# Startup of the conditional-layer recurrence: building the per-batch layer in PSUM, the first recurrence step, and the hand-offs among PE, ACT and DVE in the first half block

A Trainium2 kernel in raw Bass, reviewed for correctness before it was run.

## The reference

~~~python
import numpy as np
import jax
import jax.numpy as jnp
def _softmax(x, axis=-1):
    return jax.nn.softmax(x, axis=axis)
def _gelu(x):
    return jax.nn.gelu(x, approximate=True)
def _silu(x):
    return jax.nn.silu(x)
def _sigmoid(x):
    return jax.nn.sigmoid(x)
def _layernorm(x, axis=-1, eps=1e-05):
    m = jnp.mean(x, axis=axis, keepdims=True)
    v = jnp.var(x, axis=axis, keepdims=True)
    return (x - m) / jnp.sqrt(v + eps)
def _scatter_add(tgt, idx, src, axis=0):
    return tgt.at[idx].add(src)
def _segment_sum(src, seg, n):
    return jax.ops.segment_sum(src, seg, n)
kernel_name = 'mk_cond_resid_d2_seqx_r4_5b225a'
def setup_inputs(seed: int=0):
    np.random.seed(seed)
    _w = jnp.asarray
    def _rec_inputs():
        import jax
        import jax.numpy as jnp
        _rk = jax.random.key(seed)
        x = -0.0002928 + 1 * jax.random.normal(jax.random.fold_in(_rk, 1), (2, 1024, 256), jnp.float32)
        _lenS = 1024 - jax.random.randint(jax.random.fold_in(_rk, 7), (2,), 0, max(1, 1024 // 4) + 1, jnp.int32)
        _lenS2 = 1024 - jax.random.randint(jax.random.fold_in(_rk, 8), (2,), 0, max(1, 1024 // 4) + 1, jnp.int32)
        cond_1024 = -0.00356592 + 0.997978 * jax.random.normal(jax.random.fold_in(_rk, 11), (2, 256), jnp.float32)
        return (x, cond_1024)
    x, cond_1024 = _rec_inputs()
    def _L0_cond_setup():
        import jax, jax.numpy as jnp
        import numpy as np
        B, T, D = (128, 32, 256)
        ADA, INTER, RANK = (256, 256, 8)
        LN_EPS = 1e-05
        def _layernorm(x, g, b):
            mu = jnp.mean(x, axis=-1, keepdims=True)
            var = jnp.var(x, axis=-1, keepdims=True)
            return (x - mu) * jax.lax.rsqrt(var + LN_EPS) * g + b
        key = jax.random.key(seed)
        ks = jax.random.split(key, 9)
        return {'x': jax.random.normal(ks[0], (B, T, D), dtype=jnp.float32), 'ada_emb': jax.random.normal(ks[1], (B, ADA), dtype=jnp.float32), 'base_layer': jax.random.normal(ks[2], (D, D), dtype=jnp.float32), 'w1': jax.random.normal(ks[3], (ADA, INTER), dtype=jnp.float32) * 0.02, 'b1': jnp.zeros((INTER,), dtype=jnp.float32), 'w2': jax.random.normal(ks[4], (INTER, 2 * D * RANK), dtype=jnp.float32) * 0.02, 'b2': jnp.zeros((2 * D * RANK,), dtype=jnp.float32), 'ln_g': jnp.ones((ADA,), dtype=jnp.float32), 'ln_b': jnp.zeros((ADA,), dtype=jnp.float32)}
    _L0_cond_all = _L0_cond_setup()
    _L0_cond_in = {k: v for k, v in _L0_cond_all.items() if k in ('base_layer', 'w1', 'b1', 'w2', 'b2', 'ln_g', 'ln_b')}
    del _L0_cond_all
    def _L1_cond_setup():
        import jax, jax.numpy as jnp
        import numpy as np
        N, T, D, H = (64, 128, 256, 256)
        key = jax.random.key(seed)
        k1, k2, k3, k4 = jax.random.split(key, 4)
        x = jax.random.normal(k1, (N, T, D), dtype=jnp.float32)
        h0 = jax.random.normal(k2, (N, H), dtype=jnp.float32)
        Wx = jax.random.normal(k3, (D, H), dtype=jnp.float32) / np.sqrt(D)
        Wh = jax.random.normal(k4, (H, H), dtype=jnp.float32) / np.sqrt(H)
        b = jnp.zeros((H,), dtype=jnp.float32)
        return {'x': x, 'h0': h0, 'Wx': Wx, 'Wh': Wh, 'b': b}
    _L1_cond_all = _L1_cond_setup()
    _L1_cond_in = {k: v for k, v in _L1_cond_all.items() if k in ('Wx', 'Wh', 'b')}
    del _L1_cond_all
    return {'x': x, 'cond_1024': cond_1024, 'L0_cond_base_layer': _L0_cond_in['base_layer'], 'L0_cond_w1': _L0_cond_in['w1'], 'L0_cond_b1': _L0_cond_in['b1'], 'L0_cond_w2': _L0_cond_in['w2'], 'L0_cond_b2': _L0_cond_in['b2'], 'L0_cond_ln_g': _L0_cond_in['ln_g'], 'L0_cond_ln_b': _L0_cond_in['ln_b'], 'L1_cond_Wx': _L1_cond_in['Wx'], 'L1_cond_Wh': _L1_cond_in['Wh'], 'L1_cond_b': _L1_cond_in['b']}
def reference(x, cond_1024, L0_cond_base_layer, L0_cond_w1, L0_cond_b1, L0_cond_w2, L0_cond_b2, L0_cond_ln_g, L0_cond_ln_b, L1_cond_Wx, L1_cond_Wh, L1_cond_b):
    import jax
    import jax.numpy as jnp
    def _L0_cond_ref(x, ada_emb, base_layer, w1, b1, w2, b2, ln_g, ln_b):
        import jax, jax.numpy as jnp
        import numpy as np
        B, T, D = (128, 32, 256)
        ADA, INTER, RANK = (256, 256, 8)
        LN_EPS = 1e-05
        def _layernorm(x, g, b):
            mu = jnp.mean(x, axis=-1, keepdims=True)
            var = jnp.var(x, axis=-1, keepdims=True)
            return (x - mu) * jax.lax.rsqrt(var + LN_EPS) * g + b
        b, t, d = x.shape
        ae = _layernorm(ada_emb, ln_g, ln_b)
        h = jax.nn.gelu(ae @ w1 + b1, approximate=False)
        xw = h @ w2 + b2
        x_a, x_b = jnp.split(xw, 2, axis=-1)
        x_a = x_a.reshape(b, d, RANK)
        x_b = x_b.reshape(b, d, RANK)
        layer = base_layer[None, :, :] + jnp.einsum('bdr,bkr->bdk', x_a, x_b)
        out = jnp.einsum('btc,bco->bto', x, layer)
        return x + out
    def _L1_cond_ref(x, h0, Wx, Wh, b):
        import jax, jax.numpy as jnp
        import numpy as np
        N, T, D, H = (64, 128, 256, 256)
        xW = jnp.einsum('ntd,dh->nth', x, Wx) + b
        xW_t = jnp.swapaxes(xW, 0, 1)
        def step(prev_h, xw):
            next_h = jnp.tanh(prev_h @ Wh + xw)
            return (next_h, next_h)
        _, h_t = jax.lax.scan(step, h0, xW_t)
        return jnp.swapaxes(h_t, 0, 1)
    x = x + _L0_cond_ref(x, cond_1024, L0_cond_base_layer, L0_cond_w1, L0_cond_b1, L0_cond_w2, L0_cond_b2, L0_cond_ln_g, L0_cond_ln_b)
    x = x + _L1_cond_ref(x, cond_1024, L1_cond_Wx, L1_cond_Wh, L1_cond_b)
    return x
_drawn_inputs = setup_inputs
def setup_inputs(seed=0):
    import zlib
    import numpy as np
    out = dict(_drawn_inputs(seed))
    spreads = {'L0_cond_b1': (0.0, 0.8),
     'L0_cond_b2': (0.0, 0.1),
     'L0_cond_ln_g': (1.0, 0.6),
     'L0_cond_ln_b': (0.0, 0.8),
     'L1_cond_b': (0.0, 0.8)}
    factors = {'L1_cond_Wh': 5.885}
    for name, (base, spread) in spreads.items():
        noise = np.random.default_rng([zlib.crc32(name.encode()), seed]).standard_normal(out[name].shape)
        drawn = base * np.exp(spread * noise) if base else spread * noise
        out[name] = jnp.asarray(drawn.astype(out[name].dtype))
    for name, factor in factors.items():
        out[name] = (out[name] * factor).astype(out[name].dtype)
    return out
~~~

## The kernel before

This version failed with a data race:

~~~text
PsumBankConflict: PSUM bank conflict (core 0): PE WRITE(pre1) and the earlier Activation READ(pre1) both use PSUM bank 4, partitions 0-31, and nothing orders them: the earlier instruction is Activation instruction #30 and engine PE is only synchronized with Activation instructions through #29. Two engines may not access one 2048-byte PSUM bank within the same 32-partition quadrant at the same time, reads included and whether or not their bytes overlap (here partitions 0-127 on Activation and 0-127 on PE): the bank is one single-ported RAM per partition and the hardware does not arbitrate. On trn2 the NEFF runs to completion and NRT reports TRAINIUM_NC_ERROR_TYPE_PSUM_COLLISION (NRT_EXEC_COMPLETED_WITH_ERR, code 1004), a colliding read can return corrupted data and a colliding Activation or DVE write is mostly dropped; measured for every pairing of a PE write, an Activation read or write and a DVE read or write in one block, clean across quadrants and across banks. Order the two with a semaphore wait, or put them on different banks. (neuron-cc's scheduler fences such pairs, in a pass concourse does not run; Tile serializes the accesses to each PSUM bank.)
Prior Instruction I-23891 : ACT TensorCopy wait:S[s_lmm]>=1 out=[dt.float16@lay_s_set:[[2048, 128], [1, 256]]] in=[dt.float32@pre1_set:[[1024, 128], [1, 256]]]  update:S[s_layhi]++1
[cut]
~~~

~~~python
from contextlib import ExitStack
import numpy as np
import concourse.bass as bass
from concourse import mybir
F32, F16 = mybir.dt.float32, mybir.dt.float16
ACT, ALU = mybir.ActivationFunctionType, mybir.AluOpType
P = 128
NB = 2
T = 1024
D = 256
NM = D // P
RANK = 8
COLS = NM * NB
BLOCK = 32
HALF = BLOCK // 2
NBLOCK = T // BLOCK
SCALE = 256.0
LN_EPS = 1e-5
A, B = 0, 1
def cond_recurrence(nc, x, cond, base, w1, b1, w2, b2, ln_g, ln_b, wx, wh, b, out):
    ctx = ExitStack()
    with ctx:
        def sb(name, shape, dt=F32):
            return ctx.enter_context(nc.sbuf_tensor(name, shape, dt))
        def pb(name, shape, dt=F32):
            return ctx.enter_context(nc.psum_tensor(name, shape, dt))
        def sem(name):
            return ctx.enter_context(nc.semaphore(name))
        ident = sb("ident", [P, P])
        ident16 = sb("ident16", [P, P], F16)
        wh_f = sb("wh_f", [P, NM, D])
        wx_f = sb("wx_f", [P, NM, D])
        base_f = sb("base_f", [P, NM, D])
        w1_f = sb("w1_f", [P, NM, D])
        w2_f = sb("w2_f", [P, NM, 2 * D * RANK])
        wh_s = sb("wh_s", [P, 2, NM, D], F16)
        wx_s = sb("wx_s", [P, 2, NM, D], F16)
        base_s = sb("base_s", [P, 2, NM, D], F16)
        lay_s = sb("lay_s", [P, 2, NB, NM, D], F16)
        b_row = sb("b_row", [1, D])
        b_rest = sb("b_rest", [1, D])
        b_parts = sb("b_parts", [1, 3, D], F16)
        b_w = sb("b_w", [P, D], F16)
        ones = sb("ones", [P, HALF * NB], F16)
        cond_r = sb("cond_r", [NB, D])
        cond_n = sb("cond_n", [NB, D])
        cond_c = sb("cond_c", [P, COLS])
        stats = sb("stats", [NB, 6])
        mv = sb("mv", [NB, 2])
        veps = sb("veps", [NB, 1])
        rstd = sb("rstd", [NB, 2])
        warm = sb("warm", [NB, 1])
        vec_r = sb("vec_r", [3 * NM, P])
        vec_c = sb("vec_c", [P, 3, NM])
        ae = sb("ae", [P, NM, NB])
        hid = sb("hid", [P, NM, NB])
        hid_s = sb("hid_s", [P, NM, 2, NB], F16)
        w2_s = sb("w2_s", [P, 2, NM, 2 * D * RANK], F16)
        b2_q = sb("b2_q", [4, P * RANK])
        ab_f = sb("ab_f", [P, 4, NB, RANK])
        ab_st = sb("ab_st", [P, 4, NB, 4, RANK], F16)
        ab_t = sb("ab_t", [NB * 4 * RANK, 4, P], F16)
        xa_s = sb("xa_s", [NB * 4 * RANK, 2, NB, BLOCK], F16)
        x_in = sb("x_in", [P, P])
        x_f = sb("x_f", [P, BLOCK, NM, NB])
        x_s = sb("x_s", [P, 2, NM, NB, BLOCK], F16)
        y_new = sb("y_new", [P, BLOCK, NM, NB])
        y_cur = sb("y_cur", [P, BLOCK, NM, NB])
        y_s = sb("y_s", [P, 2, BLOCK, NM, NB], F16)
        h_f = sb("h_f", [P, BLOCK, COLS])
        h_pre = sb("h_pre", [P, 2, NM, NB], F16)
        h_rnd = sb("h_rnd", [P, 2, NM, NB], F16)
        h_lo = sb("h_lo", [P, 2, NM, NB], F16)
        o_sum = sb("o_sum", [P, HALF * COLS])
        o_row = sb("o_row", [HALF * COLS, P])
        acc = [pb(f"acc{par}", [P, 512]) for par in range(2)]
        pre = [pb(f"pre{half}", [P, NM, 512]) for half in range(2)]
        p_w = pb("p_w", [P, 512])
        p_f = pb("p_f", [P, 512])
        s_cond, s_vec, s_w1, s_b2, s_base = sem("s_cond"), sem("s_vec"), sem("s_w1"), sem("s_b2"), sem("s_base")
        s_w2 = [sem(f"s_w2_{n}") for n in range(4 * NM)]
        s_wh, s_wx, s_b, s_bw = sem("s_wh"), sem("s_wx"), sem("s_b"), sem("s_bw")
        s_ident = sem("s_ident")
        s_ones = sem("s_ones")
        s_hi = sem("s_hi")
        s_split = sem("s_split")
        s_bparts = sem("s_bparts")
        s_var = sem("s_var")
        s_sqrt = sem("s_sqrt")
        s_norm = sem("s_norm")
        s_turn0 = sem("s_turn0")
        s_condc = sem("s_condc")
        s_vecc = sem("s_vecc")
        s_ae = sem("s_ae")
        s_hmm = sem("s_hmm")
        s_hid = sem("s_hid")
        s_hidhi = sem("s_hidhi")
        s_w2hi = sem("s_w2hi")
        s_w2lo = sem("s_w2lo")
        s_abcol = sem("s_abcol")
        s_abst = sem("s_abst")
        s_abt = sem("s_abt")
        s_abts = sem("s_abts")
        s_lmm = sem("s_lmm")
        s_basehi = sem("s_basehi")
        s_baselo = sem("s_baselo")
        s_xa = sem("s_xa")
        s_xahi = sem("s_xahi")
        s_xas = sem("s_xas")
        s_layhi = sem("s_layhi")
        s_layer = sem("s_layer")
        s_link = sem("s_link")
        s_sum = [sem("s_sumA"), sem("s_sumB")]
        s_presum = [sem("s_presumA"), sem("s_presumB")]
        s_hpre = [sem("s_hpreA"), sem("s_hpreB")]
        s_hrnd = [sem("s_hrndA"), sem("s_hrndB")]
        s_hf = [sem("s_hfA"), sem("s_hfB")]
        s_hlo = [sem("s_hloA"), sem("s_hloB")]
        s_hkeep = [sem("s_hkeepA"), sem("s_hkeepB")]
        s_fill = sem("s_fill")
        s_b2turn, s_b2seed = sem("s_b2turn"), sem("s_b2seed")
        s_xhi0, s_yhi0, s_ylo0, s_yrest = sem("s_xhi0"), sem("s_yhi0"), sem("s_ylo0"), sem("s_yrest")
        s_laysum = sem("s_laysum")
        s_seed = [sem("s_seed0"), sem("s_seed1")]
        s_xload = sem("s_xload")
        s_xfree = sem("s_xfree")
        s_xturn = sem("s_xturn")
        s_xsplit = sem("s_xsplit")
        s_ymm = sem("s_ymm")
        s_ysplit = sem("s_ysplit")
        s_osum = sem("s_osum")
        s_oturn = sem("s_oturn")
        s_orow = sem("s_orow")
        s_store = sem("s_store")
        s_ofree = sem("s_ofree")
        s_own = sem("s_own")
        W2_PIECES = [(q, k) for q in range(4) for k in range(NM)]
        def tile_of_ab(q):
            return slice(q * P * RANK, (q + 1) * P * RANK)
        x_rows = x.rearrange("b t (m p) -> t m b p", p=P)
        out_rows = out.rearrange("b t (m p) -> t m b p", p=P)
        cols = lambda ap: ap.rearrange("p t m b -> p (t m b)")
        def take(eng, s, n):
            eng.wait_ge(s, n)
            eng.sem_clear(s)
        PARTS = [(0, 0), (1, 0), (0, 1), (1, 1)]
        LAYER = [(bb, mo, ki, pw, px) for bb in range(NB) for mo in range(NM) for ki in range(NM) for pw, px in PARTS]
        PRODUCTS = [(mo, None, 0, 0) for mo in range(NM)] + [(mo, ki, pw, py) for mo in range(NM) for ki in range(NM)
                                                             for pw, py in PARTS]
        INPUT = sorted(PRODUCTS, key=lambda product: product[0])
        TILES = [(mo, ki) for mo in range(NM) for ki in range(NM)]
        BASE = [(bb, c, pw) for bb in range(NB) for c in range(2 * NM) for pw in range(2)]
        FILL, FIRST_FILL, LAYERS, SEED = 2, 6, 8, 10
        def z_cols(half, u):
            at = (half * (HALF // 2) + u // 2) * COLS
            return slice(at, at + COLS)
        block = ctx.enter_context(nc.Block())
        @block.sync
        def _(sync):
            def load_w2(n):
                q, k = W2_PIECES[n]
                sync.dma_start(w2_f[:, k, tile_of_ab(q)], w2[k * P:(k + 1) * P, tile_of_ab(q)]).then_inc(s_w2[n], 16)
            sync.dma_start(cond_r[:, :], cond).then_inc(s_cond, 16)
            load_w2(0)
            sync.dma_start(w1_f[:, :, :], w1.rearrange("(k p) n -> p k n", p=P)).then_inc(s_w1, 16)
            for n in range(1, len(W2_PIECES)):
                load_w2(n)
                if n == 3:
                    sync.dma_start(x_in[:, :], x_rows[0:BLOCK]).then_inc(s_xload, 16)
            sync.dma_start(base_f[:, :, :], base.rearrange("(k p) n -> p k n", p=P)).then_inc(s_base, 16)
            sync.dma_start(wh_f[:, :, :], wh.rearrange("(k p) n -> p k n", p=P)).then_inc(s_wh, 16)
            sync.dma_start(wx_f[:, :, :], wx.rearrange("(k p) n -> p k n", p=P)).then_inc(s_wx, 16)
            sync.wait_ge(s_xfree, 1)
            sync.dma_start(x_in[:, :], x_rows[BLOCK:2 * BLOCK]).then_inc(s_xload, 16)
            sync.sem_inc(s_ofree, 1)
            def store(q, t0, more=True):
                sync.wait_ge(s_orow, q + 1)
                sync.dma_start(out_rows[t0], o_row[:, :]).then_inc(s_store, 16)
                sync.wait_ge(s_store, (q + 1) * 16)
                if more:
                    sync.sem_inc(s_ofree, 1)
            with sync.Fori(0, NBLOCK - 2) as i:
                sync.wait_ge(s_xfree, i + 2)
                sync.dma_start(x_in[:, :], x_rows[bass.ds((i + 2) * BLOCK, BLOCK)]).then_inc(s_xload, 16)
                for half in range(2):
                    store(i * 2 + half, bass.ds(i * BLOCK + half * HALF, HALF))
            for q in range(2 * (NBLOCK - 2), 2 * NBLOCK):
                store(q, slice(q * HALF, (q + 1) * HALF), more=q < 2 * NBLOCK - 1)
        @block.gpsimd
        def _(pool):
            nc.gpsimd.memset(ident[:, :], 0.0).then_inc(s_ident, 1)
            nc.gpsimd.memset(ident16[:, :], 0.0).then_inc(s_ident, 1)
            nc.gpsimd.memset(ones[:, :], 1.0).then_inc(s_ones, 1)
            nc.gpsimd.memset(b_w[:, :], 0.0).then_inc(s_ones, 1)
            nc.gpsimd.memset(ab_st[:, :, :, :, :], 0.0).then_inc(s_ones, 1)
            pool.wait_ge(s_ident, 2)
            for e in (ident, ident16):
                nc.gpsimd.affine_select(out=e[:, :], in_=e[:, :], compare_op=ALU.not_equal, fill=1.0,
                                        base=0, pattern=[[-1, P]], channel_multiplier=1).then_inc(s_ident, 1)
            pool.dma_start(b_row[:, :], b.rearrange("(a n) -> a n", a=1)).then_inc(s_b, 16)
            pool.dma_start(b2_q[:, :], b2.rearrange("(q n) -> q n", q=4)).then_inc(s_b2, 16)
            def step(n, ins):
                ins.then_inc(s_bparts, 1)
                pool.wait_ge(s_bparts, n)
            pool.wait_ge(s_b, 16)
            step(1, nc.gpsimd.tensor_scalar(b_row[:, :], b_row[:, :], SCALE, None, ALU.mult))
            step(2, nc.gpsimd.tensor_copy(b_parts[:, 0, :], b_row[:, :]))
            step(3, nc.gpsimd.tensor_sub(b_rest[:, :], b_row[:, :], b_parts[:, 0, :]))
            step(4, nc.gpsimd.tensor_copy(b_parts[:, 1, :], b_rest[:, :]))
            step(5, nc.gpsimd.tensor_sub(b_parts[:, 2, :], b_rest[:, :], b_parts[:, 1, :]))
            pool.wait_ge(s_ones, 2)
            pool.dma_start(b_w[0:3, :], b_parts[0:1, :, :]).then_inc(s_bw, 16)
        @block.tensor
        def _(pe):
            turned = [0]
            def turn_x():
                turned[0] += 1
                pe.wait_ge(s_xload, 16 * turned[0])
                nc.tensor.transpose(p_w[:, 0:P], x_in[:, :], ident[:, :]).then_inc(s_xturn, 1)
            def turn_out(last=False):
                pe.wait_ge(s_osum, 1)
                if not last:
                    pe.sem_clear(s_osum)
                nc.tensor.transpose(p_w[0:HALF * COLS, 0:P], o_sum[:, :], ident[:, :]).then_inc(s_oturn, 1)
            def layer_products(todo):
                py = p_w[:, P:2 * P].rearrange("p (m b t) -> p m b t", m=NM, b=NB)
                for bb, mo, ki, pw, px in todo:
                    last = nc.tensor.matmul(py[:, mo, bb, :], lay_s[:, pw, bb, ki, mo * P:(mo + 1) * P],
                                            x_s[:, px, ki, bb, :], start=(bb, mo, ki, pw, px) == LAYER[0],
                                            stop=True, skip_group_check=True)
                return last
            def input_products(half, todo):
                t = slice(half * HALF, (half + 1) * HALF)
                for mo, ki, pw, py in todo:
                    dst = pre[half][:, mo, 0:HALF * NB]
                    out_channels = slice(mo * P, (mo + 1) * P)
                    if ki is None:
                        last = nc.tensor.matmul(dst, b_w[:, out_channels], ones[:, :], start=True, stop=True,
                                                skip_group_check=True)
                    else:
                        last = nc.tensor.matmul(dst, wx_s[:, pw, ki, out_channels], y_s[:, py, t, ki, :],
                                                start=False, stop=True, skip_group_check=True)
                return last
            def share(todo, n, k):
                return todo[k * n:(k + 1) * n]
            def base_products(todo):
                for bb, c, pw in todo:
                    cols_c = slice(c * P, (c + 1) * P)
                    last = nc.tensor.matmul(pre[B][:, bb, cols_c], ident16[:, :],
                                            base_s[:, pw].rearrange("p k n -> p (k n)")[:, cols_c],
                                            start=(bb, c, pw) == BASE[0], stop=True, skip_group_check=True)
                return last
            def state_products(todo, h):
                for pw, mo, ki in todo:
                    last = nc.tensor.matmul(pre[A][:, mo, 0:NB], wh_s[:, pw, ki, mo * P:(mo + 1) * P], h[:, 0, ki, :],
                                            start=False, stop=True, skip_group_check=True)
                return last
            def clear_states(half):
                pe.sem_clear(s_hpre[half])
                pe.sem_clear(s_hrnd[half])
            def chain_step(half, u, last=False):
                par = u % 2
                full = acc[par][:, z_cols(half, u)].rearrange("p (m b) -> p m b", b=NB)
                def onto(dst, pw, mo, ki, h):
                    return nc.tensor.matmul(dst, wh_s[:, pw, ki, mo * P:(mo + 1) * P], h[:, par, ki, :],
                                            start=False, stop=True, skip_group_check=True)
                for ki in range(NM):
                    pe.wait_ge(s_hpre[half], NM * u + ki + 1)
                    for mo in range(NM):
                        for pw in range(2):
                            onto(full[:, mo, :], pw, mo, ki, h_pre)
                if not last:
                    pe.wait_ge(s_hrnd[half], u + 1)
                    for mo in range(NM):
                        for ki in range(NM):
                            done = onto(pre[half][:, mo, u * NB:(u + 1) * NB], 0, mo, ki, h_rnd)
                        done.then_inc(s_presum[half], 1)
                pe.wait_ge(s_hlo[half], u + 1)
                for mo, ki in TILES:
                    done = onto(full[:, mo, :], 0, mo, ki, h_lo)
                done.then_inc(s_sum[half], 1)
            def half_steps(half, first=False, last=False):
                for u in range(1 if first else 0, HALF):
                    seeded = (SEED <= u < SEED + 2 and not (last and half == B)) or (first and u < 3)
                    if seeded:
                        pe.wait_ge(s_seed[u % 2], 1)
                    chain_step(half, u, last=last and half == B and u == HALF - 1)
                    if seeded:
                        pe.sem_clear(s_seed[u % 2])
                    if first and u < 5:
                        summed = base_products(share(BASE, 2, u + 3))
                        if u % 2 == 0:
                            summed.then_inc(s_laysum, 1)
                    if u == 1 and not first:
                        turn_out()
                    fill = u - (FIRST_FILL if first else FILL)
                    if 0 <= fill < 3 and not (last and half == B):
                        if fill == 0 and half == B:
                            take(pe, s_ysplit, 1)
                        if first and fill == 0:
                            pe.wait_ge(s_layer, 2 * NB)
                            pe.wait_ge(s_yrest, 1)
                        filled = input_products(1 - half, share(INPUT, 6, fill))
                        if fill == 2:
                            filled.then_inc(s_fill, 1)
                    if u == 6 and not first:
                        clear_states(1 - half)
                    if u == 7 and not first:
                        pe.sem_clear(s_hlo[1 - half])
                    if half == A and not last:
                        if u == 5:
                            turn_x()
                        if u == LAYERS + 1:
                            take(pe, s_xsplit, 1)
                        if LAYERS < u <= LAYERS + 5:
                            product = layer_products(share(LAYER, 7, u - LAYERS - 1))
                        if u == LAYERS + 5:
                            product.then_inc(s_ymm, 1)
            pe.wait_ge(s_ident, 4)
            pe.wait_ge(s_cond, 16)
            for k in range(NM):
                nc.tensor.transpose(p_w[:, k * NB:(k + 1) * NB], cond_r[:, k * P:(k + 1) * P], ident[0:NB, 0:NB])
            pe.wait_ge(s_vec, 48)
            nc.tensor.transpose(p_w[:, 64:64 + 3 * NM], vec_r[:, :], ident[0:3 * NM, 0:3 * NM]).then_inc(s_turn0, 1)
            pe.wait_ge(s_norm, 1)
            for k in range(NM):
                last = nc.tensor.transpose(acc[0][:, k * NB:(k + 1) * NB], cond_n[:, k * P:(k + 1) * P],
                                           ident[0:NB, 0:NB])
            last.then_inc(s_turn0, 1)
            pe.wait_ge(s_ae, 1)
            pe.wait_ge(s_w1, 16)
            for mo in range(NM):
                for k in range(NM):
                    last = nc.tensor.matmul(p_w[:, 256 + mo * NB:256 + (mo + 1) * NB], w1_f[:, k, mo * P:(mo + 1) * P],
                                            ae[:, k, :], start=k == 0, stop=k == NM - 1)
            last.then_inc(s_hmm, 1)
            pe.wait_ge(s_b2, 16)
            for r in range(RANK):
                nc.tensor.transpose(acc[1][:, 64 + 4 * r:64 + 4 * (r + 1)],
                                    b2_q[:, :].rearrange("q (p r) -> q r p", r=RANK)[:, r, :], ident[0:4, 0:4])
            pe.wait_ge(s_ones, 3)
            nc.tensor.matmul(acc[0][:, 64:64 + P], ident16[:, :], ab_st[:, 0:2].rearrange("p q b s r -> p (q b s r)"),
                             start=True, stop=True, skip_group_check=True).then_inc(s_b2turn, 1)
            pe.wait_ge(s_hid, 1)
            pe.wait_ge(s_b2seed, 1)
            for n, (q, k) in enumerate(W2_PIECES):
                if n == 2:
                    turn_x()
                for pw, ready in ((0, s_w2hi), (1, s_w2lo)):
                    pe.wait_ge(ready, n + 1)
                    for r in range(RANK):
                        c = 64 + (q * RANK + r) * 2 * NB
                        w = w2_s[:, pw, k, tile_of_ab(q)].rearrange("p (d r) -> p r d", r=RANK)
                        last = nc.tensor.matmul(acc[0][:, c:c + 2 * NB], w[:, r, :],
                                                hid_s[:, k].rearrange("p s b -> p (s b)"),
                                                start=False, stop=True, skip_group_check=True)
            last.then_inc(s_abcol, 1)
            def turn_ab(side, bank):
                for k in range(NM):
                    q = 2 * side + k
                    done = nc.tensor.matmul(pre[A][0:NB * 4 * RANK, bank, k * P:(k + 1) * P],
                                            ab_st[:, q].rearrange("p b s r -> p (b s r)"), ident16[:, :],
                                            start=k == 0, stop=True, skip_group_check=True)
                done.then_inc(s_abt, 1)
            py = p_w[:, P:2 * P].rearrange("p (m c) -> p m c", m=NM)
            pe.wait_ge(s_xsplit, 1)
            pe.wait_ge(s_baselo, 1)
            for mo in range(NM):
                for ki in range(NM):
                    for pw, px in PARTS:
                        nc.tensor.matmul(py[:, mo, :], base_s[:, pw, ki, mo * P:(mo + 1) * P],
                                         x_s[:, px, ki, :, :].rearrange("p b t -> p (b t)"),
                                         start=mo + ki + pw + px == 0, stop=True, skip_group_check=True)
            pe.wait_ge(s_abst, 1)
            turn_ab(1, 0)
            pe.wait_ge(s_abst, 2)
            for bb in range(NB):
                rows = slice(bb * 4 * RANK, (bb + 1) * 4 * RANK)
                for ki in range(NM):
                    for px in range(2):
                        xa = nc.tensor.matmul(acc[1][rows, bb * BLOCK:(bb + 1) * BLOCK],
                                              ab_st[:, ki, bb].rearrange("p s r -> p (s r)"), x_s[:, px, ki, bb, :],
                                              start=ki + px == 0, stop=True, skip_group_check=True)
            xa.then_inc(s_xa, 1)
            turn_ab(0, 1)
            base_products(share(BASE, 4, 0))
            pe.sem_clear(s_xsplit)
            pe.wait_ge(s_abts, 1)
            pe.wait_ge(s_xas, 1)
            for mo in range(NM):
                for px in range(2):
                    product = nc.tensor.matmul(py[:, mo, :], ab_t[:, 2 + mo, :],
                                               xa_s[:, px, :, :].rearrange("p b t -> p (b t)"),
                                               start=False, stop=True, skip_group_check=True)
            product.then_inc(s_ymm, 1)
            for par in range(2):
                nc.tensor.matmul(acc[par][:, 0:HALF * COLS], ident16[:, :], ident16[:, 0:HALF * COLS], start=True,
                                 stop=True, skip_group_check=True)
            pe.wait_ge(s_abts, 2)
            for bb in range(NB):
                rows = slice(bb * 4 * RANK, (bb + 1) * 4 * RANK)
                for k in range(NM):
                    layer = nc.tensor.matmul(pre[B][:, bb, k * D:(k + 1) * D], ab_t[rows, k, :],
                                             ab_t[rows, 2:4, :].rearrange("p k d -> p (k d)"), start=bb == 1 and k == 0,
                                             stop=True, skip_group_check=True)
                layer.then_inc(s_lmm, 1)
            pe.wait_ge(s_bw, 16)
            input_products(A, [product for product in INPUT if product[1] is None])
            pe.wait_ge(s_hi, 2)
            pe.wait_ge(s_hpre[A], NM)
            state_products([(0, mo, ki) for mo, ki in TILES], h_pre)
            pe.wait_ge(s_hlo[A], 1)
            state_products([(0, mo, ki) for mo, ki in TILES], h_lo)
            pe.wait_ge(s_split, 3)
            state_products([(1, mo, 0) for mo in range(NM)], h_pre)
            pe.wait_ge(s_yhi0, 1)
            input_products(A, [product for product in INPUT if product[1] is not None and product[3] == 0])
            pe.wait_ge(s_ylo0, 1)
            input_products(A, [product for product in INPUT if product[1] is not None and product[3] == 1])
            pe.wait_ge(s_split, 4)
            for mo in range(NM):
                state_products([(1, mo, 1)], h_pre).then_inc(s_presum[A], 1)
            base_products(share(BASE, 4, 1)).then_inc(s_laysum, 1)
            half_steps(A, first=True)
            for _ in range(NBLOCK - 2):
                half_steps(B)
                half_steps(A)
            half_steps(B)
            half_steps(A, last=True)
            half_steps(B, last=True)
            turn_out(last=True)
        @block.scalar
        def _(act):
            def give_pre(n, m, src, func, scale):
                nc.scalar.activation(h_pre[:, n % 2, m, :], src, func, scale=scale).then_inc(s_hpre[(n // HALF) % 2], 1)
            def give_h(n, src, func, scale, rounded=True, final=False):
                half = (n // HALF) % 2
                if not final:
                    nc.scalar.activation(p_f[:, 0:COLS], src, func, scale=scale).then_inc(s_hf[half], 1)
                if rounded:
                    nc.scalar.activation(h_rnd[:, n % 2].rearrange("p m b -> p (m b)"), src, func,
                                         scale=scale).then_inc(s_hrnd[half], 1)
                nc.scalar.activation(h_f[:, (n - 1) % BLOCK, :], src, func, scale=scale).then_inc(s_hkeep[half], 1)
            def layer_high(bb, k, ready, n):
                act.wait_ge(ready, n)
                nc.scalar.copy(lay_s[:, 0, bb, k, :], pre[B][:, bb, k * D:(k + 1) * D]).then_inc(s_layhi, 1)
            def first_step():
                for m in range(NM):
                    act.wait_ge(s_presum[A], m + 1)
                    give_pre(1, m, pre[A][:, m, 0:NB], ACT.Tanh, 1.0 / SCALE)
                src = pre[A][:, :, 0:NB]
                nc.scalar.activation(p_f[:, 0:COLS].rearrange("p (m b) -> p m b", b=NB), src, ACT.Tanh,
                                     scale=1.0 / SCALE).then_inc(s_hf[A], 1)
                nc.scalar.activation(h_rnd[:, 1], src, ACT.Tanh, scale=1.0 / SCALE).then_inc(s_hrnd[A], 1)
                nc.scalar.activation(h_f[:, 0, :].rearrange("p (m b) -> p m b", b=NB), src, ACT.Tanh,
                                     scale=1.0 / SCALE).then_inc(s_hkeep[A], 1)
            def half_block(half, first=False, last=False):
                for u in range(1 if first else 0, HALF):
                    final = last and u == HALF - 1
                    n = half * HALF + u + 1
                    if not final:
                        for m in range(NM):
                            act.wait_ge(s_presum[half], NM * u + m + 1)
                            give_pre(n, m, pre[half][:, m, u * NB:(u + 1) * NB], ACT.Tanh, 1.0 / SCALE)
                    act.wait_ge(s_sum[half], u if first else u + 1)
                    give_h(n, acc[u % 2][:, z_cols(half, u)], ACT.Tanh, 1.0 / SCALE,
                           rounded=not (last and u >= HALF - 2), final=final)
                    if u == 1 and not first:
                        act.sem_clear(s_presum[1 - half])
                        act.sem_clear(s_sum[1 - half])
                    if first and u in (1, 3, 5):
                        bb, k = divmod((u + 1) // 2, NM)
                        layer_high(bb, k, s_laysum, (u + 1) // 2)
                    if first and u == 6:
                        act.wait_ge(s_yrest, 1)
                        nc.scalar.copy(y_cur[:, :, :, :].rearrange("p t m b -> p (t m b)"),
                                       y_new[:, :, :, :].rearrange("p t m b -> p (t m b)"))
            for n, v in enumerate((ln_g, ln_b, b1)):
                act.dma_start(vec_r[n * NM:(n + 1) * NM, :], v.rearrange("(m p) -> m p", p=P)).then_inc(s_vec, 16)
            act.wait_ge(s_var, 1)
            nc.scalar.activation(rstd[:, 1:2], veps[:, :], ACT.Sqrt).then_inc(s_sqrt, 1)
            nc.scalar.activation(warm[:, :], veps[:, :], ACT.Gelu)
            def w2_high(n):
                q, k = W2_PIECES[n]
                act.wait_ge(s_w2[n], 16)
                nc.scalar.copy(w2_s[:, 0, k, tile_of_ab(q)], w2_f[:, k, tile_of_ab(q)]).then_inc(s_w2hi, 1)
            for n in range(3):
                w2_high(n)
            act.wait_ge(s_hmm, 1)
            act.wait_ge(s_vecc, 1)
            for m in range(NM):
                for dst in (hid_s[:, m, 0, :], hid[:, m, :]):
                    last = nc.scalar.activation(dst, p_w[:, 256 + m * NB:256 + (m + 1) * NB], ACT.Gelu, bias=vec_c[:, 2, m:m + 1])
            last.then_inc(s_hidhi, 1)
            def high(dst, src, s):
                act.wait_ge(s, 16)
                nc.scalar.activation(dst[:, 0].rearrange("p k n -> p (k n)"),
                                     src[:, :, :].rearrange("p k n -> p (k n)"), ACT.Copy,
                                     scale=SCALE).then_inc(s_hi, 1)
            for n in range(3, len(W2_PIECES)):
                w2_high(n)
                if n == 5:
                    act.wait_ge(s_xturn, 1)
                    nc.scalar.copy(cols(x_f[:, :, :, :]), p_w[:, 0:P]).then_inc(s_xfree, 1)
                    nc.scalar.copy(x_s[:, 0], p_w[:, 0:P].rearrange("p (t m b) -> p m b t", m=NM, b=NB)).then_inc(s_xhi0, 1)
            act.wait_ge(s_base, 16)
            nc.scalar.copy(base_s[:, 0].rearrange("p k n -> p (k n)"),
                           base_f[:, :, :].rearrange("p k n -> p (k n)")).then_inc(s_basehi, 1)
            act.wait_ge(s_condc, 1)
            for m in range(NM):
                give_pre(0, m, cond_c[:, m * NB:(m + 1) * NB], ACT.Copy, 1.0)
            give_h(0, cond_c[:, :], ACT.Copy, 1.0)
            high(wx_s, wx_f, s_wx)
            high(wh_s, wh_f, s_wh)
            for n, side in enumerate((1, 0)):
                act.wait_ge(s_abt, n + 1)
                nc.scalar.copy(ab_t[:, 2 * side:2 * side + 2, :].rearrange("p q d -> p (q d)"),
                               pre[A][0:NB * 4 * RANK, n, 0:NM * P]).then_inc(s_abts, 1)
            layer_high(0, 0, s_lmm, 1)
            first_step()
            half_block(A, first=True)
            for _ in range(NBLOCK - 2):
                half_block(B)
                half_block(A)
            half_block(B)
            half_block(A)
            half_block(B, last=True)
        @block.vector
        def _(dve):
            px = p_w[:, 0:P].rearrange("p (t m b) -> p m b t", m=NM, b=NB)
            def keep_x():
                take(dve, s_xturn, 1)
                nc.vector.tensor_copy(cols(x_f[:, :, :, :]), p_w[:, 0:P]).then_inc(s_xfree, 1)
            def split_x_high():
                nc.vector.tensor_copy(x_s[:, 0], px).then_inc(s_own, 1)
            def split_x_low():
                dve.wait_ge(s_own, 1)
                nc.vector.tensor_sub(x_s[:, 1], px, x_s[:, 0]).then_inc(s_xsplit, 1)
            def finish_y():
                take(dve, s_ymm, 1)
                py = p_w[:, P:2 * P].rearrange("p (m b t) -> p t m b", m=NM, b=NB)
                nc.vector.scalar_tensor_tensor(y_new[:, :, :, :], x_f[:, :, :, :], 2.0, py,
                                               ALU.mult, ALU.add).then_inc(s_own, 1)
            def split_y_high():
                dve.wait_ge(s_own, 2)
                nc.vector.tensor_copy(cols(y_s[:, 0]), cols(y_new[:, :, :, :])).then_inc(s_own, 1)
            def split_y_low():
                take(dve, s_own, 3)
                nc.vector.tensor_sub(cols(y_s[:, 1]), cols(y_new[:, :, :, :]), cols(y_s[:, 0])).then_inc(s_ysplit, 1)
            def keep_y():
                nc.vector.tensor_copy(cols(y_cur[:, :, :, :]), cols(y_new[:, :, :, :])).then_inc(s_own, 1)
                take(dve, s_own, 1)
            def sum_out(half):
                steps = slice(half * HALF, (half + 1) * HALF)
                nc.vector.tensor_add(o_sum[:, :], cols(y_cur[:, steps]),
                                     h_f[:, steps, :].rearrange("p t c -> p (t c)")).then_inc(s_osum, 1)
            def row_out(last=False):
                dve.wait_ge(s_oturn, 1)
                dve.wait_ge(s_ofree, 1)
                if not last:
                    dve.sem_clear(s_oturn)
                    dve.sem_clear(s_ofree)
                nc.vector.tensor_copy(o_row[:, :], p_w[0:HALF * COLS, 0:P]).then_inc(s_orow, 1)
            def seed(half, par):
                early = pre[half][:, :, 0:HALF * NB].rearrange("p m (t q b) -> p t q m b", q=2, b=NB)[:, :, par]
                at = half * (HALF // 2) * COLS
                full = acc[par][:, at:at + (HALF // 2) * COLS].rearrange("p (t m b) -> p t m b", m=NM, b=NB)
                nc.vector.tensor_copy(full, early).then_inc(s_seed[par], 1)
            def chain_step(half, u):
                par = u % 2
                dve.wait_ge(s_hf[half], u + 1)
                nc.vector.tensor_sub(h_lo[:, par].rearrange("p m b -> p (m b)"), p_f[:, 0:COLS],
                                     h_pre[:, par].rearrange("p m b -> p (m b)")).then_inc(s_hlo[half], 1)
            def layer_low(bb, k):
                dve.wait_ge(s_layhi, bb * NM + k + 1)
                nc.vector.tensor_sub(lay_s[:, 1, bb, k, :], pre[B][:, bb, k * D:(k + 1) * D],
                                     lay_s[:, 0, bb, k, :]).then_inc(s_layer, 1)
            def half_steps(half, first=False, last=False):
                for u in range(1 if first else 0, HALF):
                    chain_step(half, u)
                    if first and u == 1:
                        y_high0(B)
                        dve.wait_ge(s_yhi0, 2)
                        y_low0(B, s_yrest)
                    if first and 2 <= u < 2 + 2 * NB:
                        layer_low((u - 2) // NM, (u - 2) % NM)
                    if not first:
                        if u == 0:
                            dve.wait_ge(s_hkeep[half], 1)
                            sum_out(1 - half)
                        if u == 1:
                            dve.sem_clear(s_hf[1 - half])
                            dve.sem_clear(s_hkeep[1 - half])
                        if u == 2 and half == A:
                            keep_y()
                        if u == 3:
                            row_out()
                    if SEED - 1 <= u < SEED + 1 and not (last and half == B):
                        if u == SEED - 1:
                            take(dve, s_fill, 1)
                        dve.wait_ge(s_hkeep[half], u + 1)
                        seed(1 - half, (u - 1) % 2)
                    if half == B and not last and u == 0:
                        split_y_low()
                    if half == B or last:
                        continue
                    if u == 6:
                        keep_x()
                    if u == 7:
                        split_x_high()
                    if u == LAYERS:
                        split_x_low()
                    if u == LAYERS + 6:
                        finish_y()
                    if u == LAYERS + 7:
                        split_y_high()
            def y_new0(half):
                t = slice(half * HALF, (half + 1) * HALF)
                py = p_w[:, P:2 * P].rearrange("p (m b t) -> p t m b", m=NM, b=NB)
                return nc.vector.scalar_tensor_tensor(y_new[:, t], x_f[:, t], 2.0, py[:, t], ALU.mult, ALU.add)
            def y_high0(half):
                t = slice(half * HALF, (half + 1) * HALF)
                nc.vector.tensor_copy(cols(y_s[:, 0, t]), cols(y_new[:, t])).then_inc(s_yhi0, 1)
            def y_low0(half, done):
                t = slice(half * HALF, (half + 1) * HALF)
                nc.vector.tensor_sub(cols(y_s[:, 1, t]), cols(y_new[:, t]), cols(y_s[:, 0, t])).then_inc(done, 1)
            count = [0]
            def linked(ins):
                count[0] += 1
                ins.then_inc(s_link, 1)
                dve.wait_ge(s_link, count[0])
            nc.vector.memset(acc[1][0:NB * 4 * RANK, 0:NB * BLOCK], 0.0)
            dve.wait_ge(s_cond, 16)
            linked(nc.vector.bn_stats(stats[:, :], cond_r[:, :]))
            linked(nc.vector.bn_aggr(mv[:, :], stats[:, :]))
            linked(nc.vector.tensor_scalar(veps[:, :], mv[:, 1:2], LN_EPS, None, ALU.add))
            dve.sem_inc(s_var, 1)
            dve.wait_ge(s_sqrt, 1)
            linked(nc.vector.reciprocal(rstd[:, 0:1], rstd[:, 1:2]))
            linked(nc.vector.tensor_scalar(rstd[:, 1:2], rstd[:, 0:1], rstd[:, 0:1], veps[:, 0:1], ALU.mult, ALU.mult))
            linked(nc.vector.tensor_scalar(rstd[:, 1:2], rstd[:, 1:2], -0.5, 1.5, ALU.mult, ALU.add))
            linked(nc.vector.tensor_mul(rstd[:, 0:1], rstd[:, 0:1], rstd[:, 1:2]))
            nc.vector.tensor_scalar(cond_n[:, :], cond_r[:, :], mv[:, 0:1], rstd[:, 0:1],
                                    ALU.subtract, ALU.mult).then_inc(s_norm, 1)
            dve.wait_ge(s_turn0, 1)
            nc.vector.tensor_copy(cond_c[:, :], p_w[:, 0:COLS]).then_inc(s_condc, 1)
            nc.vector.tensor_copy(vec_c[:, :, :].rearrange("p v m -> p (v m)"),
                                  p_w[:, 64:64 + 3 * NM]).then_inc(s_vecc, 1)
            dve.wait_ge(s_vecc, 1)
            dve.wait_ge(s_turn0, 2)
            for k in range(NM):
                last = nc.vector.tensor_scalar(ae[:, k, :], acc[0][:, k * NB:(k + 1) * NB], vec_c[:, 0, k:k + 1],
                                               vec_c[:, 1, k:k + 1], ALU.mult, ALU.add)
            last.then_inc(s_ae, 1)
            def w2_low(n):
                q, k = W2_PIECES[n]
                dve.wait_ge(s_w2hi, n + 1)
                nc.vector.tensor_sub(w2_s[:, 1, k, tile_of_ab(q)], w2_f[:, k, tile_of_ab(q)],
                                     w2_s[:, 0, k, tile_of_ab(q)]).then_inc(s_w2lo, 1)
            for n in range(2):
                w2_low(n)
            dve.wait_ge(s_b2turn, 1)
            pab = acc[0][:, 64:64 + 4 * RANK * 2 * NB].rearrange("p (c s b) -> p s b c", s=2, b=NB)
            b2_c = acc[1][:, 64:64 + 4 * RANK].rearrange("p (r q) -> p q r", q=4)
            for bb in range(NB):
                seeded = nc.vector.tensor_copy(pab[:, 1, bb].rearrange("p (q r) -> p q r", r=RANK), b2_c)
            seeded.then_inc(s_b2seed, 1)
            dve.wait_ge(s_hidhi, 1)
            nc.vector.tensor_sub(hid_s[:, :, 1, :], hid[:, :, :], hid_s[:, :, 0, :]).then_inc(s_hid, 1)
            def low(dst, src, k, n):
                dve.wait_ge(s_hi, n)
                nc.vector.scalar_tensor_tensor(dst[:, 1, k, :], src[:, k, :], SCALE, dst[:, 0, k, :],
                                               ALU.mult, ALU.subtract).then_inc(s_split, 1)
            for n in range(2, len(W2_PIECES)):
                w2_low(n)
                if n == 5:
                    dve.wait_ge(s_xhi0, 1)
                    nc.vector.tensor_sub(x_s[:, 1], px, x_s[:, 0]).then_inc(s_xsplit, 1)
            dve.wait_ge(s_basehi, 1)
            nc.vector.tensor_sub(base_s[:, 1].rearrange("p k n -> p (k n)"), base_f[:, :, :].rearrange("p k n -> p (k n)"),
                                 base_s[:, 0].rearrange("p k n -> p (k n)")).then_inc(s_baselo, 1)
            chain_step(A, 0)
            low(wx_s, wx_f, 0, 1)
            dve.wait_ge(s_abcol, 1)
            for bb in range(NB):
                last = nc.vector.tensor_reduce(ab_f[:, :, bb, :], pab[:, :, bb].rearrange("p s (q r) -> p q r s", r=RANK),
                                               mybir.AxisListType.X, ALU.add)
            linked(last)
            for side, hi, lo in ((1, slice(0, 4, 2), slice(1, 4, 2)), (0, slice(0, 2), slice(2, 4))):
                q = slice(2 * side, 2 * side + 2)
                st = ab_st[:, q].rearrange("p q b s r -> p (q b) s r")
                full = ab_f[:, q].rearrange("p q b r -> p (q b) r").unsqueeze(2).broadcast_to([P, 2 * NB, 2, RANK])
                linked(nc.vector.tensor_copy(st[:, :, hi, :], full))
                nc.vector.tensor_sub(st[:, :, lo, :], full, st[:, :, hi, :]).then_inc(s_abst, 1)
            low(wx_s, wx_f, 1, 1)
            dve.wait_ge(s_xa, 1)
            xa = acc[1][0:NB * 4 * RANK, 0:NB * BLOCK].rearrange("p (b t) -> p b t", b=NB)
            linked(nc.vector.tensor_copy(xa_s[:, 0], xa))
            nc.vector.tensor_sub(xa_s[:, 1], xa, xa_s[:, 0]).then_inc(s_xas, 1)
            low(wh_s, wh_f, 0, 2)
            dve.wait_ge(s_ymm, 1)
            linked(y_new0(A))
            y_high0(A)
            dve.wait_ge(s_yhi0, 1)
            y_low0(A, s_ylo0)
            low(wh_s, wh_f, 1, 2)
            y_new0(B).then_inc(s_link, 1)
            dve.sem_clear(s_ymm)
            dve.wait_ge(s_presum[A], NM)
            for par in (1, 0):
                seed(A, par)
            dve.wait_ge(s_link, count[0] + 1)
            half_steps(A, first=True)
            for _ in range(NBLOCK - 2):
                half_steps(B)
                half_steps(A)
            half_steps(B)
            half_steps(A, last=True)
            half_steps(B, last=True)
            dve.wait_ge(s_hkeep[A], 1)
            sum_out(B)
            row_out(last=True)
def kernel(x, cond_1024, L0_cond_base_layer, L0_cond_w1, L0_cond_b1, L0_cond_w2, L0_cond_b2, L0_cond_ln_g,
           L0_cond_ln_b, L1_cond_Wx, L1_cond_Wh, L1_cond_b):
    import concourse.bacc as bacc
    from concourse.bass_utils import run_bass_kernel_spmd
    ins = dict(x=x, cond=cond_1024, base=L0_cond_base_layer, w1=L0_cond_w1, b1=L0_cond_b1, w2=L0_cond_w2,
               b2=L0_cond_b2, ln_g=L0_cond_ln_g, ln_b=L0_cond_ln_b, wx=L1_cond_Wx, wh=L1_cond_Wh, b=L1_cond_b)
    nc = bacc.Bacc("TRN2", target_bir_lowering=False, num_devices=1)
    arrays, args = {}, {}
    for name, a in ins.items():
        a = np.ascontiguousarray(a)
        arrays[f"{name}_dram"] = a
        args[name] = nc.dram_tensor(f"{name}_dram", a.shape, mybir.dt.from_np(a.dtype), kind="ExternalInput").ap()
    args["out"] = nc.dram_tensor("out_dram", (NB, T, D), F32, kind="ExternalOutput").ap()
    cond_recurrence(nc, **args)
    r = run_bass_kernel_spmd(nc, [arrays], core_ids=[0])
    return r.results[0]["out_dram"]
~~~

## The change

The change removes PSUM bank sharing between engines while the per-batch layer is built and the recurrence starts. All base products for one batch's bank finish before ACT takes its high parts, and DVE takes the low parts only after ACT has left that bank. The first step waits for DVE's seeds before it reads `pre[A]`, and it gives the rounded state last, so PE writes that bank only after ACT's reads.

~~~diff
--- before.py
+++ after.py
@@ -100,9 +100,8 @@
         s_abcol = sem("s_abcol")
         s_abst = sem("s_abst")
         s_abt = sem("s_abt")
         s_abts = sem("s_abts")
-        s_lmm = sem("s_lmm")
         s_basehi = sem("s_basehi")
         s_baselo = sem("s_baselo")
         s_xa = sem("s_xa")
         s_xahi = sem("s_xahi")
@@ -286,11 +285,11 @@
                         pe.wait_ge(s_seed[u % 2], 1)
                     chain_step(half, u, last=last and half == B and u == HALF - 1)
                     if seeded:
                         pe.sem_clear(s_seed[u % 2])
-                    if first and u < 5:
-                        summed = base_products(share(BASE, 2, u + 3))
-                        if u % 2 == 0:
+                    if first and u < 3:
+                        summed = base_products(BASE[7 + 3 * u:10 + 3 * u])
+                        if u == 2:
                             summed.then_inc(s_laysum, 1)
                     if u == 1 and not first:
                         turn_out()
                     fill = u - (FIRST_FILL if first else FILL)
@@ -382,9 +381,9 @@
                                               ab_st[:, ki, bb].rearrange("p s r -> p (s r)"), x_s[:, px, ki, bb, :],
                                               start=ki + px == 0, stop=True, skip_group_check=True)
             xa.then_inc(s_xa, 1)
             turn_ab(0, 1)
-            base_products(share(BASE, 4, 0))
+            base_products(BASE[0:4])
             pe.sem_clear(s_xsplit)
             pe.wait_ge(s_abts, 1)
             pe.wait_ge(s_xas, 1)
             for mo in range(NM):
@@ -399,12 +398,11 @@
             pe.wait_ge(s_abts, 2)
             for bb in range(NB):
                 rows = slice(bb * 4 * RANK, (bb + 1) * 4 * RANK)
                 for k in range(NM):
-                    layer = nc.tensor.matmul(pre[B][:, bb, k * D:(k + 1) * D], ab_t[rows, k, :],
-                                             ab_t[rows, 2:4, :].rearrange("p k d -> p (k d)"), start=bb == 1 and k == 0,
-                                             stop=True, skip_group_check=True)
-                layer.then_inc(s_lmm, 1)
+                    nc.tensor.matmul(pre[B][:, bb, k * D:(k + 1) * D], ab_t[rows, k, :],
+                                     ab_t[rows, 2:4, :].rearrange("p k d -> p (k d)"), start=bb == 1 and k == 0,
+                                     stop=True, skip_group_check=True)
             pe.wait_ge(s_bw, 16)
             input_products(A, [product for product in INPUT if product[1] is None])
             pe.wait_ge(s_hi, 2)
             pe.wait_ge(s_hpre[A], NM)
@@ -419,9 +417,10 @@
             input_products(A, [product for product in INPUT if product[1] is not None and product[3] == 1])
             pe.wait_ge(s_split, 4)
             for mo in range(NM):
                 state_products([(1, mo, 1)], h_pre).then_inc(s_presum[A], 1)
-            base_products(share(BASE, 4, 1)).then_inc(s_laysum, 1)
+            base_products(BASE[4:8]).then_inc(s_laysum, 1)
+            base_products(BASE[8:10])
             half_steps(A, first=True)
             for _ in range(NBLOCK - 2):
                 half_steps(B)
                 half_steps(A)
@@ -440,21 +439,21 @@
                 if rounded:
                     nc.scalar.activation(h_rnd[:, n % 2].rearrange("p m b -> p (m b)"), src, func,
                                          scale=scale).then_inc(s_hrnd[half], 1)
                 nc.scalar.activation(h_f[:, (n - 1) % BLOCK, :], src, func, scale=scale).then_inc(s_hkeep[half], 1)
-            def layer_high(bb, k, ready, n):
-                act.wait_ge(ready, n)
+            def layer_high(bb, k):
+                act.wait_ge(s_laysum, bb + 1)
                 nc.scalar.copy(lay_s[:, 0, bb, k, :], pre[B][:, bb, k * D:(k + 1) * D]).then_inc(s_layhi, 1)
             def first_step():
+                act.wait_ge(s_seed[0], 1)
                 for m in range(NM):
-                    act.wait_ge(s_presum[A], m + 1)
                     give_pre(1, m, pre[A][:, m, 0:NB], ACT.Tanh, 1.0 / SCALE)
                 src = pre[A][:, :, 0:NB]
                 nc.scalar.activation(p_f[:, 0:COLS].rearrange("p (m b) -> p m b", b=NB), src, ACT.Tanh,
                                      scale=1.0 / SCALE).then_inc(s_hf[A], 1)
-                nc.scalar.activation(h_rnd[:, 1], src, ACT.Tanh, scale=1.0 / SCALE).then_inc(s_hrnd[A], 1)
                 nc.scalar.activation(h_f[:, 0, :].rearrange("p (m b) -> p m b", b=NB), src, ACT.Tanh,
                                      scale=1.0 / SCALE).then_inc(s_hkeep[A], 1)
+                nc.scalar.activation(h_rnd[:, 1], src, ACT.Tanh, scale=1.0 / SCALE).then_inc(s_hrnd[A], 1)
             def half_block(half, first=False, last=False):
                 for u in range(1 if first else 0, HALF):
                     final = last and u == HALF - 1
                     n = half * HALF + u + 1
@@ -467,11 +466,10 @@
                            rounded=not (last and u >= HALF - 2), final=final)
                     if u == 1 and not first:
                         act.sem_clear(s_presum[1 - half])
                         act.sem_clear(s_sum[1 - half])
-                    if first and u in (1, 3, 5):
-                        bb, k = divmod((u + 1) // 2, NM)
-                        layer_high(bb, k, s_laysum, (u + 1) // 2)
+                    if first and u <= 2 * NB:
+                        layer_high((u - 1) // NM, (u - 1) % NM)
                     if first and u == 6:
                         act.wait_ge(s_yrest, 1)
                         nc.scalar.copy(y_cur[:, :, :, :].rearrange("p t m b -> p (t m b)"),
                                        y_new[:, :, :, :].rearrange("p t m b -> p (t m b)"))
@@ -515,9 +513,8 @@
             for n, side in enumerate((1, 0)):
                 act.wait_ge(s_abt, n + 1)
                 nc.scalar.copy(ab_t[:, 2 * side:2 * side + 2, :].rearrange("p q d -> p (q d)"),
                                pre[A][0:NB * 4 * RANK, n, 0:NM * P]).then_inc(s_abts, 1)
-            layer_high(0, 0, s_lmm, 1)
             first_step()
             half_block(A, first=True)
             for _ in range(NBLOCK - 2):
                 half_block(B)
@@ -571,9 +568,9 @@
                 dve.wait_ge(s_hf[half], u + 1)
                 nc.vector.tensor_sub(h_lo[:, par].rearrange("p m b -> p (m b)"), p_f[:, 0:COLS],
                                      h_pre[:, par].rearrange("p m b -> p (m b)")).then_inc(s_hlo[half], 1)
             def layer_low(bb, k):
-                dve.wait_ge(s_layhi, bb * NM + k + 1)
+                dve.wait_ge(s_layhi, NM * (bb + 1))
                 nc.vector.tensor_sub(lay_s[:, 1, bb, k, :], pre[B][:, bb, k * D:(k + 1) * D],
                                      lay_s[:, 0, bb, k, :]).then_inc(s_layer, 1)
             def half_steps(half, first=False, last=False):
                 for u in range(1 if first else 0, HALF):
~~~

## The check

The check is the build for the chip, then a run in the instruction-level simulator with its race detector on. The run must end, and the outputs must be finite and agree with the reference within bounds. The ways it can end:

A. it passes
B. a data race: two accesses to the same memory (SBUF, PSUM or DRAM) that nothing orders, a PSUM bank conflict among them
C. a semaphore race: a wait that different increments can meet, or an increment or clear that is not ordered with a wait and can change what the wait sees
D. deadlock or hang: instructions wait on each other for ever, whether the build finds the cycle, the simulator stops, or the run times out
E. NaN or inf turns up in an output or on the way
F. wrong values: finite, but they differ from the reference by more than the check allows
G. a read of memory that was never written or still holds another tile's data, or an access out of bounds
H. the build refuses the kernel: no space, an operand or instruction that the hardware rules do not allow, or a check of the builder such as low-precision accumulation
I. the chip stops the program with an error

## The review, before the run

**Layer banks.** `pre[B]` occupies bank 4 for bb=0 and bank 5 for bb=1. `BASE` has 16 entries, issued as [0:4], [4:8], [8:10], then `BASE[7 + 3 * u:10 + 3 * u]` for u=1 and 2, which is [10:13] and [13:16]. Each product is issued once.
- `BASE[0]` clears bank 4, so the k=1 layer product overwrites and `BASE[4:8]` accumulates. Bank 5 is started by the bb=1, k=0 layer product. Safe.
- `s_laysum` reaches 1 after `BASE[4:8]` and 2 after `BASE[13:16]`. `act.wait_ge(s_laysum, bb + 1)` therefore covers every PE write to that bank. This closes the reported conflict.
- ACT increments `s_layhi` at u=1..4. DVE waits for `NM * (bb + 1)`, so both ACT reads of a bank end before DVE enters it.
- PE reuses the banks at u=6 after `pe.wait_ge(s_layer, 2 * NB)`. Safe.

**First step.** DVE waits for `s_presum[A]` at 2 and seeds par 1, then par 0. `s_seed[0]` therefore means both reads of `pre[A]` are over.
- PE clears `s_seed[0]` only at u=2. By then it has waited at u=1 for `s_hpre[A]` at 3, which ACT gives after its own seed wait. That clear is ordered.
- `h_rnd` is now last, and PE touches `pre[A]` only after `s_hrnd[A]` reaches 2. Safe.
- `p_f` is reused after DVE's `chain_step(A, 0)`, which precedes the seeds. Safe.

**Deadlock.** DVE at u=2 waits for ACT's u=2 copy. That copy needs PE's step 2, which needs `s_hlo` from a DVE instruction already issued. ACT's wait for `s_laysum` 2 at u=3 is met after PE's step 2. There is no cycle.

**Steady loop.**
- Acc seeds wait for `s_hkeep` before writing a bank ACT was reading.
- `row_out` at u=3 precedes `turn_x` at u=5 through `s_hlo`.
- `s_ymm` and `s_xsplit` are cleared after their startup use.
- Block counts match: 32 A halves, 32 B halves, 32 x loads.

**Least trusted: `s_xturn`.** The startup `turn_x()` in the W2 loop raises it to 1. Its consumer is `act.wait_ge(s_xturn, 1)`, and nothing clears it there. The next `turn_x()` runs on PE at u=5 of the first A half and makes it 2.

DVE at u=6 runs `take(dve, s_xturn, 1)`. The old increment already satisfies that wait, and the clear follows at once.

No other chain orders the two. DVE's `chain_step(A, 6)` needs `s_hf[A]` at 7, hence ACT's h6, hence `s_sum[A]` at 5. PE gives that in `chain_step(A, 5)`, which comes before `turn_x()` in program order. DVE therefore knows PE only up to the instruction before the transpose.

The second increment may land before or after the clear. If after, a stale 1 remains for the next block. The copy `p_w[:, 0:P]` to `x_f` is also unordered with PE's transpose into bank 6. The PSUM page of the Trainium skill counts such a PE write against a DVE read as a collision.

The timing margin is small, since both sides start from the end of step 5. The semaphore fault comes first in DVE's program order, because the wait and clear precede the copy. The detector could instead report the bank access. If it credits a wait with every increment that has already landed, the run may pass.

**Numerics.** The sums are regrouped only; the fp16 high and low parts are unchanged. No unwritten read was found.

Chances: A 0.29, B 0.23, C 0.40, D 0.02, E 0.01, F 0.03, G 0.01, H 0.01, I 0.00

Forecast: C

## The result

The version failed with a semaphore race.

~~~text
SemaphoreRace: DVE (I-32322) clears semaphore 172:s_xturn from 2 to 0 but is not ordered after these increments of it, which may then land after it:
  PE (I-541) (incremented it to 2)
~~~

## The repair

A later version passed the same check. Against the failing version:

~~~diff
--- before.py
+++ after.py
@@ -525,8 +525,10 @@
         @block.vector
         def _(dve):
             px = p_w[:, 0:P].rearrange("p (t m b) -> p m b t", m=NM, b=NB)
+            turned = [1]
             def keep_x():
-                take(dve, s_xturn, 1)
+                turned[0] += 1
+                dve.wait_ge(s_xturn, turned[0])
                 nc.vector.tensor_copy(cols(x_f[:, :, :, :]), p_w[:, 0:P]).then_inc(s_xfree, 1)
             def split_x_high():
                 nc.vector.tensor_copy(x_s[:, 0], px).then_inc(s_own, 1)
~~~

## Why

The fault is in the count of `s_xturn`, in lines that the change left alone.

PE's first `turn_x()` is in the startup loop over `W2_PIECES`, at `if n == 2:`. Its transpose ends in `.then_inc(s_xturn, 1)`, so the semaphore becomes 1. The consumer of that turn is ACT, with `act.wait_ge(s_xturn, 1)`. No engine clears the semaphore between that wait and DVE's first `keep_x()`.

The next `turn_x()` is in PE's `half_steps(A, first=True)`, under `if u == 5:`, after `chain_step` of the same trip. It raises the semaphore to 2. On DVE the matching `keep_x()` is reached at `if u == 6:` and began with `take(dve, s_xturn, 1)`, which is a wait for 1 followed by `sem_clear`. The startup increment alone meets that wait, so the wait says nothing about the second transpose.

Nothing else on DVE covers it. At u = 6 `chain_step` waits for `s_hf[A]` at 7. The increments of that semaphore are one for state 0, one in `first_step`, and one for each of ACT's trips u = 1 to 5. ACT's trip u = 5 waits for `s_sum[A]` at 5, which PE gives inside `chain_step(A, 5)`. That is just before the transpose in PE's program order.

In the simulated run the transpose had in fact finished, so the value was 2 at the clear. The detector still reports "clears semaphore 172:s_xturn from 2 to 0" and names the PE increment to 2 as the one not ordered before the clear. The copy out of `p_w[:, 0:P]`, which follows the clear, had no order with that transpose either. The run stopped before any report about it.

If the increment had landed after the clear, a 1 would have been left over. The next `take` could then pass one turn early, and so could those after it for as long as a 1 stayed over.

The repair sets `turned = [1]` on DVE to count the startup turn. It raises the count on each `keep_x()` and waits for the running total without clearing. The first `keep_x()` waits for 2, which only the u = 5 transpose can bring about. The totals agree. PE turns once at startup, once in the first A half and once in each of the `NBLOCK - 2` = 30 loop halves A, which makes 32. DVE calls `keep_x()` 31 times and waits for 2 to 32. The DVE loop is a Python `range`, so the totals are constants in unrolled code.

This cures the fault. The clear is gone, and the copy into `x_f` is now ordered after the transpose it reads. All four changed lines belong to the repair.

The repaired version passes the whole check with the layer and first-step changes untouched, so those hold in that run. The same `s_xturn` lines stood in the version before, whose run stopped on the `pre1` bank conflict. That version was not run past that point.

What the evidence does not settle is whether the transpose could finish late enough on a chip to give wrong rows.

## On a chip

It can do harm. The premature wait lets DVE read `p_w` while PE's transpose writes the same bank and partitions, which the Trainium skill's PSUM page says raises a collision error and can corrupt the read; or DVE takes the previous block's x, and a late increment leaves the count one ahead. In the simulated run the transpose had already landed, so how often a chip would lose this race is not shown.

## The review in hindsight

The review named the cause and the letter. The deciding step was to set `s_xturn` beside the other semaphores used both at startup and in the loop. It noted that "`s_ymm` and `s_xsplit` are cleared after their startup use", and then found for `s_xturn` that "nothing clears it there".

It then followed `s_hf[A]` at 7 back to `s_sum[A]` at 5. This showed that DVE knows PE only up to the instruction before the transpose. The tool message agrees to the number, with the semaphore at 2 when DVE clears it.

One loose end was "If it credits a wait with every increment that has already landed, the run may pass". The increment had landed by the clear, and the detector still objected; the wait for 1 did not require it. Whether it had landed by the time of the wait is not shown.

## What to carry to other kernels

When a semaphore that is cleared every trip is also used in a startup path, check that its value is zero when the loop takes over or that the waits count the startup increments; a startup increment that is neither cleared nor counted can let the first wait pass early. Go through all such semaphores side by side, including those a change does not touch, since an earlier failure can hide the next one. In unrolled code, waiting for a running total that counts the startup increments, with no clear, avoids both the leftover and the clear that must be ordered; check also that the increments land in a known order, as those of PE's transposes do here and those of overlapping DMAs need not. A value that happens to be high enough at run time is not an order: for another engine's increment, the wait itself, or another chain of waits, must require it.
